# A change to a kernel

A Trainium2 kernel in raw Bass. Each change is traced through the code before it is run; then its result is given, and at the end why.

## The inputs

The reference program's inputs, by name, type and shape:

~~~text
r_gnn_feature: float32 [512, 128]
ids: int32 [512, 33]
tbl_0: float32 [12500, 128]
tbl_1: float32 [1000, 128]
tbl_2: float32 [1000, 128]
tbl_3: float32 [12500, 128]
tbl_4: float32 [1000, 128]
tbl_5: float32 [12500, 128]
tbl_6: float32 [1000, 128]
tbl_7: float32 [1000, 128]
tbl_8: float32 [1250, 128]
tbl_9: float32 [125000, 128]
tbl_10: float32 [1250, 128]
tbl_11: float32 [12500, 128]
tbl_12: float32 [1000, 128]
tbl_13: float32 [1000, 128]
tbl_14: float32 [1000, 128]
tbl_15: float32 [12500, 128]
tbl_16: float32 [12500, 128]
tbl_17: float32 [1000, 128]
tbl_18: float32 [1250, 128]
tbl_19: float32 [1000, 128]
tbl_20: float32 [1250, 128]
tbl_21: float32 [1250, 128]
tbl_22: float32 [1250, 128]
tbl_23: float32 [1250, 128]
tbl_24: float32 [1250, 128]
tbl_25: float32 [12500, 128]
tbl_26: float32 [12500, 128]
tbl_27: float32 [1250, 128]
tbl_28: float32 [1250, 128]
tbl_29: float32 [1250, 128]
tbl_30: float32 [1250, 128]
tbl_31: float32 [1250, 128]
tbl_32: float32 [1000, 128]
W_top1: float32 [384, 512]
b_top1: float32 [512]
W_top2: float32 [512, 256]
b_top2: float32 [256]
W_top3: float32 [256, 1]
L0_rec_attn_W: float32 [128, 128]
L0_rec_attn_b: float32 [128]
~~~

## The kernel

This version passes the check below. Parts that the changes do not touch are left out, as marked.

~~~python
from contextlib import ExitStack
import concourse.bass as bass
from concourse import mybir
F32 = mybir.dt.float32
I32 = mybir.dt.int32
ALU = mybir.AluOpType
ACT = mybir.ActivationFunctionType
AX = mybir.AxisListType
P = 128
FIELDS = 33
HOPS = FIELDS // 2
WIDE = FIELDS + HOPS
PAIRS = FIELDS * HOPS
CUT = HOPS * HOPS
HALVES = ((0, CUT), (CUT, PAIRS))
BATCH = 512
TILES = BATCH // P
QUADS = 4
STRIP = 32
STRIPS = P // STRIP
STEPS = P // QUADS
SIDE = FIELDS - 1
BAND = SIDE * WIDE
GROUP = P // SIDE
GPB = 3
ROWS = GROUP * GPB
POOLS = P // ROWS
LEFT_GROUPS = P // GROUP - POOLS * GPB
LEFT = LEFT_GROUPS * GROUP
POOL_N = POOLS + 1
CHUNK = 4
CHUNKS = STEPS // CHUNK
BUFFERS = 3
BANKF = 512
ROUNDS = 6
ROUND = QUADS * PAIRS // ROUNDS
SCALE = 100.0
POOL_AT = 8
TRANS_AT = 20
LAST = TILES - 1
L_POOL_AT = 25
STAGE_M = (0, 18, 28, STEPS)
L_BATCHES = STAGE_M[1] * QUADS // ROWS
TAIL_ROW = ROWS * L_BATCHES
TAIL_GROUPS = (P - TAIL_ROW) // GROUP
TAIL_POOLS = -(-TAIL_GROUPS // GPB)
EARLY_GROUPS = (STAGE_M[2] * QUADS - TAIL_ROW) // GROUP
TAIL_BEFORE = 2
MLP_CUT = LAST * P + TAIL_ROW + TAIL_BEFORE * ROWS
MLP_PARTS = ((LAST * P - P, LAST * P, 0), (LAST * P, MLP_CUT, 0), (0, 2 * P, P), (MLP_CUT, BATCH, MLP_CUT - LAST * P))
T2, T3A, T01, T3B = range(len(MLP_PARTS))
LAG = 2
TURN_AT = TRANS_AT + 1
TURNS = {TURN_AT + 2 * k: (2 * k, 2 * k + 1) for k in range(CHUNKS // 2)}
COPIES = {s + 1: chunks for s, chunks in TURNS.items()}
FIRST_RUN = 12
NEXT_AT = 8
AHEAD_AT = 24
FOLD_AT = POOL_AT - 2
FIRST_TURNS = {3: (2, 3), 6: (4, 5), 9: (6, 7)}
FIRST_COPIES = {2: 1, 5: 2, 6: 3, 8: 4, 9: 5, 11: 6, 12: 7}
OPENING = 2
LAST_FIELDS_AT = 18
HALF_ROWS = P // 2
H1, H2 = 512, 256
K1, C1, C2 = 3, H1 // P, H2 // P
def flat(tensor_ap, offset, dims):
    return bass.AP(tensor=tensor_ap.tensor, offset=offset, ap=dims)
def build(nc, gnn_cols, gnn_pairs, ids, table, w_top1, b_top1, w_top2, b_top2, w_top3, attn_w_cols, attn_b, out):
    band_dram = nc.dram_tensor("band_scratch", (P, BAND), F32, kind="Internal").ap()
    with ExitStack() as ctx:
        def sb(name, shape, dtype=F32):
            return ctx.enter_context(nc.sbuf_tensor(name, shape, dtype))
        def sem(name):
            return ctx.enter_context(nc.semaphore(name))
        idx_in = sb("idx_in", [P, P + TILES + 2], I32)
        idx = sb("idx", [P, P + TILES], I32)
        rows = sb("rows", [P, BUFFERS, STEPS, P])
# ... lines 79 to 96 left out
        tail_band = sb("tail_band", [P, TAIL_GROUPS, GROUP, WIDE])
# ... lines 98 to 109 left out
        x_ps = ctx.enter_context(nc.psum_tensor("x_ps", [P, 4, BANKF], F32))
        s_ps = ctx.enter_context(nc.psum_tensor("s_ps", [P, 2, BANKF], F32))
        m_ps = ctx.enter_context(nc.psum_tensor("m_ps", [P, 2, BANKF], F32))
# ... lines 113 to 134 left out
        col_ready = sem("col_ready")
        x_ready = sem("x_ready")
        fm_ready = sem("fm_ready")
        scores_done = sem("scores_done")
        max_ready = sem("max_ready")
        exp_done = sem("exp_done")
        inv_ready = sem("inv_ready")
        attn_ready = sem("attn_ready")
        band_stored = sem("band_stored")
        last_turned_stored = sem("last_turned_stored")
        pool_loaded = [sem(f"pool_loaded{i}") for i in range(2)]
        folded = sem("folded")
        tail_band_folded = sem("tail_band_folded")
        pool_done = sem("pool_done")
        pool_read = sem("pool_read")
        pool_summed = sem("pool_summed")
        layer1_done = sem("layer1_done")
        layer2_done = sem("layer2_done")
        layer3_done = sem("layer3_done")
        h1_ready = sem("h1_ready")
        h2_ready = sem("h2_ready")
        y_ready = sem("y_ready")
        gnn_layer_done = sem("gnn_layer_done")
        gnn_layer_read = sem("gnn_layer_read")
        h1_summed = sem("h1_summed")
        tail_band_loaded = [sem(f"tail_band_loaded{i}") for i in range(2)]
        y_stored = sem("y_stored")
        score_at = (BANKF - CUT, 0)
        all_scores = flat(s_ps[:, :, :], score_at[0], [[2 * BANKF, P], [1, PAIRS]])
        pool_per_batch = 16 * GROUP
        pool_per_tile = [pool_per_batch * (POOLS // 2 + 1), pool_per_batch * (POOLS // 2)]
        bands_per_stage = 16 * 2 * QUADS
        def turns_through(t, c):
            return OPENING + c if t == 0 else OPENING + CHUNKS * t + c + 1
        def pools_through(part):
            if part == T3A:
                return POOL_N * LAST + L_BATCHES + TAIL_BEFORE
            if part == T3B:
                return POOL_N * LAST + L_BATCHES + TAIL_POOLS
            return POOL_N * (MLP_PARTS[part][1] // P)
        def chunk(bank, c, pitch, n):
            return bank[:, c * pitch:c * pitch + n]
        def strip(ps, c):
            return ps[STRIP * c:STRIP * c + STRIP, :]
        def round_of(columns, slot, r):
            return flat(columns[:, :, :, :], QUADS * PAIRS * slot + ROUND * r, [[2 * QUADS * PAIRS, P], [1, ROUND]])
        def strip_of(weights, c):
            return weights[:, STRIP * c:STRIP * c + STRIP]
        def layer1_psum(part, c):
            n = MLP_PARTS[part][1] - MLP_PARTS[part][0]
            if part == T01:
                return chunk(m_ps[:, c // 2, :], c % 2, 2 * P, n)
            return chunk(x_ps[:, 3, :] if part in (T2, T3A) else m_ps[:, 1, :], c, P, n)
        def layer2_psum(part, c):
            n = MLP_PARTS[part][1] - MLP_PARTS[part][0]
            return chunk(x_ps[:, 0, :], c, 2 * P, n) if part == T01 else chunk(s_ps[:, 0, :], c, P, n)
        def layer3_psum(part):
            n = MLP_PARTS[part][1] - MLP_PARTS[part][0]
            return (x_ps[:, 1, :] if part == T01 else s_ps[:, 1, :])[0:1, 0:n]
        def hidden(h, part):
            start, end, at = MLP_PARTS[part]
            return h[:, :, at:at + end - start]
        def issue_bands(queue, stage, m0, m1, main=range(QUADS), turned_around=range(QUADS), done=band_stored):
            queue.wait_ge(attn_ready, stage + 1)
            for q in main:
                queue.dma_start(flat(band_dram, (QUADS * m0 + q) * BAND + 1,
                                     [[QUADS * BAND, m1 - m0], [WIDE + 1, SIDE], [1, HOPS]]),
                                attn[32 * q + m0:32 * q + m1, 0:SIDE * HOPS].rearrange("b (i k) -> b i k", k=HOPS)
                                ).then_inc(done, 16)
            for q in turned_around:
                queue.dma_start(flat(band_dram, (QUADS * m0 + q) * BAND + SIDE,
                                     [[QUADS * BAND, m1 - m0], [WIDE, HOPS]]),
                                attn[32 * q + m0:32 * q + m1, SIDE * HOPS:PAIRS],
                                allow_slow_non_contiguous=True).then_inc(done, 16)
        def issue_tail_bands(queue, stage):
            if stage == 1:
                queue.wait_ge(band_stored, bands_per_stage * (LAST + 2))
            else:
                queue.wait_ge(band_stored, bands_per_stage * (LAST + 3) - 16 * 2)
                queue.wait_ge(last_turned_stored, 16 * 2)
            first, end = ((0, EARLY_GROUPS), (EARLY_GROUPS, TAIL_GROUPS))[stage - 1]
            for r in range(GROUP):
                queue.dma_start(tail_band[r * SIDE:(r + 1) * SIDE, first:end, r, :],
                                flat(band_dram, (TAIL_ROW + GROUP * first + r) * BAND,
                                     [[WIDE, SIDE], [GROUP * BAND, end - first], [1, WIDE]])
                                ).then_inc(tail_band_loaded[stage - 1], 16)
        tail_banks = [x_ps[:, i, :] for i in range(4)] + [m_ps[:, 0, :]]
        block = ctx.enter_context(nc.Block())
        @block.sync
        def _(sp):
            sp.dma_start(idx_in[:, :], ids).then_inc(ids_loaded, 16)
            sp.dma_start(gnn_t[:, :], gnn_cols).then_inc(gnn_t_loaded, 16)
            sp.dma_start(attn_w_t[:, :], attn_w_cols).then_inc(attn_w_loaded, 16)
            sp.dma_start(gnn_z[:, :, :], gnn_pairs).then_inc(gnn_z_loaded, 16)
            def store_bands(stage, m0, m1):
                issue_bands(sp, stage, m0, m1)
                sp.wait_ge(band_stored, bands_per_stage * (stage + 1))
            def load_band(slot, free_at, row, groups=GPB):
                if free_at is not None:
                    sp.wait_ge(pool_done, free_at)
                for r in range(GROUP):
                    sp.dma_start(band[r * SIDE:(r + 1) * SIDE, slot, 0:groups, r, :],
                                 flat(band_dram, row * BAND + r * BAND,
                                      [[WIDE, SIDE], [GROUP * BAND, groups], [1, WIDE]])
                                 ).then_inc(pool_loaded[slot], 16)
            def load_bands(t):
                for k in range(2):
                    load_band(k, POOL_N * t if t else None, ROWS * k)
                with sp.Fori(1, POOLS // 2) as i:
                    for slot in range(2):
                        load_band(slot, 2 * i + (POOL_N * t + slot - 1), 2 * ROWS * i + ROWS * slot)
                load_band(0, POOL_N * t + POOLS - 1, POOLS * ROWS, LEFT_GROUPS)
                for slot in range(2):
                    sp.wait_ge(pool_loaded[slot], pool_per_tile[slot] * (t + 1))
            sp.wait_ge(zeros_cleared, 1)
            sp.dma_start(band_dram, zeros[:, :]).then_inc(bands_zeroed, 16)
            sp.wait_ge(bands_zeroed, 16)
            sp.wait_ge(bands_cleared, 2)
            for t in range(LAST):
                store_bands(t, 0, STEPS)
                load_bands(t)
            store_bands(LAST, STAGE_M[0], STAGE_M[1])
            for k in range(L_BATCHES):
                load_band(k % 2, POOL_N * LAST + max(k - 1, 0), ROWS * k)
            issue_bands(sp, LAST + 1, STAGE_M[1], STAGE_M[2])
            issue_tail_bands(sp, 1)
            issue_bands(sp, LAST + 2, STAGE_M[2], STAGE_M[3], turned_around=(0, 1))
            issue_tail_bands(sp, 2)
            sp.wait_ge(y_ready, len(MLP_PARTS))
            sp.dma_start(out.rearrange("b o -> o b"), y[:, :]).then_inc(y_stored, 16)
            sp.wait_ge(y_stored, 16)
        @block.gpsimd
        def _(pool):
            pool.memset(ident[:, :], 0.0).then_inc(ident_zero, 1)
            pool.wait_ge(ident_zero, 1)
            pool.affine_select(out=ident[:, :], in_=ident[:, :], compare_op=ALU.not_equal, fill=1.0, base=0,
                               pattern=[[-1, P]], channel_multiplier=1).then_inc(ident_ready, 1)
            pool.wait_ge(idx_ready, 2)
            def gather_rows(t, g, done):
                pool.indirect_dma_start(
                    rows[:, t % BUFFERS, g, :], None, table,
                    bass.IndirectOffsetOnAxis(ap=idx[:, STEPS * t + g:STEPS * t + g + 1], axis=0),
                ).then_inc(done, 16)
            def gather_last(t):
                pool.indirect_dma_start(
                    last_rows[:, t, :], None, table,
                    bass.IndirectOffsetOnAxis(ap=idx[:, P + t:P + t + 1], axis=0),
                ).then_inc(last_gathered[min(t, 1)], 16)
            def gather_group(t, g):
                gather_rows(t, g, gathered[t % BUFFERS][g // CHUNK])
            def wrap(t, c):
                pool.wait_ge(turn_copied, turns_through(t, c | 1))
                at = CHUNK * c * GROUP * WIDE
                pool.tensor_copy(flat(e_t[t % 2][:, :, :], at + FIELDS, [[P * WIDE, P], [WIDE, CHUNK * GROUP], [1, HOPS]]),
                                 flat(e_t[t % 2][:, :, :], at, [[P * WIDE, P], [WIDE, CHUNK * GROUP], [1, HOPS]])
                                 ).then_inc(wrapped, 1)
            def wraps(t, s):
                for c in COPIES.get(s, ()):
                    wrap(t, c)
            def fold(view, done):
                pool.tensor_tensor(view[:, :, 0:HOPS], view[:, :, 0:HOPS], view[:, :, FIELDS:WIDE],
                                   ALU.add).then_inc(done, 1)
            def fold_batch(slot, loaded):
                pool.wait_ge(pool_loaded[slot], loaded)
                fold(band[:, slot, :, :, :].rearrange("p g r w -> p (g r) w"), folded)
            def fold_next(t, k):
                if k < POOLS:
                    fold_batch(k % 2, pool_per_tile[k % 2] * t + pool_per_batch * (k // 2 + 1))
                else:
                    pool.wait_ge(pool_loaded[0], pool_per_tile[0] * (t + 1))
                    fold(band[:, 0, 0:LEFT_GROUPS, :, :].rearrange("p g r w -> p (g r) w"), folded)
            gather_last(0)
# ... lines 307 to 309 left out
            for s in range(STEPS):
                pool.wait_ge(scores_done, s + 1)
                if s < NEXT_AT - 1:
                    for g in range(FIRST_RUN + 3 * s, min(FIRST_RUN + 3 * s + 3, STEPS)):
# ... lines 314 to 323 left out
                if s == AHEAD_AT:
                    pool.memset(zeros[:, :], 0.0).then_inc(zeros_cleared, 1)
                    pool.memset(band[:, :, :, :, :], 0.0).then_inc(bands_cleared, 1)
                    pool.memset(tail_band[:, :, :, :], 0.0).then_inc(bands_cleared, 1)
            for t in range(1, LAST):
                for s in range(STEPS):
                    if s < AHEAD_AT or t + 2 < TILES:
                        pool.wait_ge(scores_done, STEPS * t + s + 1)
                    if s < AHEAD_AT:
                        gather_group(t + 1, STEPS - AHEAD_AT + s)
                    elif t + 2 < TILES:
                        if s == AHEAD_AT:
                            pool.wait_ge(pool_done, POOL_N * t)
                        gather_group(t + 2, s - AHEAD_AT)
                    if FOLD_AT <= s < FOLD_AT + POOL_N:
                        fold_next(t - 1, s - FOLD_AT)
                    wraps(t + 1, s)
            for k in range(POOL_N):
                fold_next(LAST - 1, k)
            for k in range(L_BATCHES):
                fold_batch(k % 2, pool_per_tile[k % 2] * LAST + pool_per_batch * (k // 2 + 1))
            for stage in range(2):
                if stage == 1:
                    issue_bands(pool, LAST + 2, STAGE_M[2], STAGE_M[3], main=(), turned_around=(2, 3),
                                done=last_turned_stored)
                pool.wait_ge(tail_band_loaded[stage], 16 * GROUP)
                lo, hi = ((0, EARLY_GROUPS), (EARLY_GROUPS, TAIL_GROUPS))[stage]
                fold(tail_band[:, lo:hi, :, :].rearrange("p g r w -> p (g r) w"), tail_band_folded)
        @block.tensor
        def _(pe):
            def pair_products(n, slot, first=False):
                pe.wait_ge(inner_ready, QUADS * n + QUADS)
                for r in range(ROUNDS):
                    if first and r < 4:
                        pe.wait_ge(gnn_layer_read, r + 1)
                    else:
                        pe.wait_ge(fm_ready, ROUNDS * n + (r - 3))
                    for c in range(STRIPS):
                        mm = pe.matmul(strip(x_ps[:, (ROUNDS * slot + r) % 4, 0:ROUND], c), strip_of(attn_w_t, c),
                                       round_of(inner, slot, r), start=True, stop=True)
                    mm.then_inc(x_ready, 1)
            def scores(n, slot, start=False, stop=False, reopened=False):
                pe.wait_ge(fm_ready, ROUNDS * n + ROUNDS)
                pe.wait_ge(col_ready, n + 1)
                for h in range(2):
                    lo, hi = HALVES[h]
                    for q in range(QUADS):
                        mm = pe.matmul(s_ps[32 * q:32 * q + 32, h, score_at[h]:score_at[h] + hi - lo],
                                       gnn_col[:, slot, q, :], fm[:, slot, q, lo:hi],
                                       start=start, stop=stop, skip_group_check=reopened)
                mm.then_inc(scores_done, 1)
            def turn_group(bank, t, g):
                at = g % CHUNK
                return pe.transpose(m_ps[:, bank, at * P:(at + 1) * P], rows[:, t % BUFFERS, g, :], ident[:, :])
            def turn_opening():
                pe.wait_ge(ident_ready, 1)
                pe.wait_ge(last_gathered[0], 16)
                pe.transpose(m_ps[:, 1, 0:P], last_rows[:, 0, :], ident[:, :])
                pe.wait_ge(first_gathered, 16)
                turn_group(0, 0, 0).then_inc(turned, 1)
            def turn_opening_rest():
                pe.wait_ge(gathered[0][0], 16 * (CHUNK - 1))
                pe.wait_ge(turn_copied, 1)
                for g in range(1, CHUNK):
                    mm = turn_group(0, 0, g)
                mm.then_inc(turned, 1)
            def turn_last_fields():
                pe.wait_ge(last_gathered[1], 16 * LAST)
                pe.wait_ge(turn_copied, turns_through(0, CHUNKS - 1))
                for t in range(1, TILES):
                    mm = pe.transpose(m_ps[:, 0, (t - 1) * P:t * P], last_rows[:, t, :], ident[:, :])
                mm.then_inc(turned, 1)
            def turn_chunks(t, chunks):
                pe.wait_ge(turn_copied, turns_through(t, chunks[0]) - 1)
                for c in chunks:
                    pe.wait_ge(gathered[t % BUFFERS][c], 16 * CHUNK * (t // BUFFERS + 1)
                               - (16 if t == BUFFERS and c == 0 else 0))
                    for g in range(CHUNK * c, CHUNK * c + CHUNK):
                        if len(chunks) == 1:
                            mm = turn_group(c % 2, t, g)
                        else:
                            at = (g - CHUNK * chunks[0]) * HALF_ROWS
                            for h in range(2):
                                lo, hi = HALF_ROWS * h, HALF_ROWS * (h + 1)
                                mm = pe.transpose(m_ps[:, h, at:at + HALF_ROWS], rows[lo:hi, t % BUFFERS, g, :],
                                                  ident[lo:hi, lo:hi])
                mm.then_inc(turned, len(chunks))
            def pool_group(bank, g, fields, bands, done):
                out = bank[:, g * GROUP * FIELDS:(g + 1) * GROUP * FIELDS]
                for c in range(STRIPS):
                    mm = pe.matmul(strip(out, c).rearrange("p (r w) -> p r w", w=FIELDS), strip_of(fields, c),
                                   bands[:, :, 0:FIELDS], start=True, stop=True)
                if done:
                    mm.then_inc(pool_done, 1)
            def pool_batch(t, row, ready, slot, read, groups=GPB):
                pe.wait_ge(folded, ready)
                if read is not None:
                    pe.wait_ge(pool_read, read)
                for g in range(groups):
                    pool_group(m_ps[:, slot, :], g, rows[:, t % BUFFERS, row + g, :], band[:, slot, g, :, :],
                               g == groups - 1)
            def pool_step(t, k):
                if k == 0 and t == LAST:
                    pe.wait_ge(pool_read, POOL_N * LAST)
                pool_batch(t, GPB * k, POOL_N * t + k + 1, k % 2, POOL_N * t + k - 1 if k >= 2 else None,
                           LEFT_GROUPS if k == POOLS else GPB)
            def mlp_layer1(part):
                pe.wait_ge(pool_summed, pools_through(part))
                if part == T2:
                    pe.wait_ge(w1_attn_loaded, 16)
                    pe.wait_ge(fm_ready, ROUNDS * STEPS * TILES)
                if part == T01:
                    pe.wait_ge(pool_read, POOL_N * LAST + L_BATCHES)
                for c in range(C1):
                    mm = pe.matmul(layer1_psum(part, c), w1[:, 1, c * P:(c + 1) * P],
                                   attn_out[:, MLP_PARTS[part][0]:MLP_PARTS[part][1]], start=True, stop=True)
                mm.then_inc(layer1_done, 1)
            def mlp_layer2(part, chunks=range(C2)):
                pe.wait_ge(h1_ready, part + 1)
                if part == T2:
                    pe.wait_ge(w23_loaded, 32)
                    pe.wait_ge(exp_done, LAST + 3)
                for c in chunks:
                    for k in range(C1):
                        mm = pe.matmul(layer2_psum(part, c), w2[:, k, c * P:(c + 1) * P],
                                       hidden(h1, part)[:, k, :], start=(k == 0), stop=(k == C1 - 1))
                    mm.then_inc(layer2_done, 1)
            def mlp_layer3(part):
                pe.wait_ge(h2_ready, C2 * (part + 1))
                if part > T2:
                    pe.wait_ge(y_ready, part)
                for k in range(C2):
                    mm = pe.matmul(layer3_psum(part), w3[:, k:k + 1], hidden(h2, part)[:, k, :],
                                   start=(k == 0), stop=(k == C2 - 1))
                mm.then_inc(layer3_done, 1)
            def gnn_layer(c):
                for k in (0, 2):
                    mm = pe.matmul(x_ps[:, c, :], w1[:, k, c * P:(c + 1) * P], gnn_t[:, :],
                                   start=(k == 0), stop=(k == 2))
                mm.then_inc(gnn_layer_done, 1)
            pe.wait_ge(gnn_t_loaded, 16)
            pe.wait_ge(w1_loaded, 32)
# ... lines 466 to 472 left out
            for t in range(TILES):
# ... lines 474 to 497 left out
                for s in range(POOL_AT + POOLS, STEPS):
# ... lines 499 to 504 left out
                    if s == TURN_AT and t > 0:
                        pe.wait_ge(pool_read, POOL_N * t)
                    if s in TURNS:
                        turn_chunks(t + 1, TURNS[s])
            base = STEPS * LAST
            for s in range(POOL_AT + POOLS, STEPS):
                pair_products(base + s, s % 2)
                if s - 1 in STAGE_M:
                    pe.wait_ge(exp_done, LAST + STAGE_M.index(s - 1))
                scores(base + s - 1, (s - 1) % 2, stop=s in STAGE_M, reopened=s - 1 >= STAGE_M[1])
                if s == POOL_AT + POOLS:
                    pool_step(LAST - 1, POOLS)
                if L_POOL_AT <= s < L_POOL_AT + L_BATCHES:
                    pool_step(LAST, s - L_POOL_AT)
            scores(STEPS * TILES - 1, 1, stop=True, reopened=True)
            mlp_layer1(T2)
            for g in range(TAIL_GROUPS):
                k = g // GPB
                if g == 0:
                    pe.wait_ge(tail_band_folded, 1)
                if g == TAIL_BEFORE * GPB:
                    mlp_layer2(T2)
                if k == 3 and g % GPB == 0:
                    mlp_layer3(T2)
                    mlp_layer1(T3A)
                    mlp_layer1(T01)
                    mlp_layer2(T3A)
                if g == EARLY_GROUPS:
                    mlp_layer2(T01, (0,))
                    pe.wait_ge(tail_band_folded, 2)
                if k == TAIL_POOLS - 1:
                    pe.wait_ge(pool_read, POOL_N * LAST + L_BATCHES - 1)
                pool_group(tail_banks[k], g % GPB, rows[:, LAST % BUFFERS, GPB * L_BATCHES + g, :], tail_band[:, g, :, :],
                           g % GPB == GPB - 1 or g == TAIL_GROUPS - 1)
            mlp_layer3(T3A)
            mlp_layer2(T01, (1,))
            mlp_layer1(T3B)
            mlp_layer3(T01)
            mlp_layer2(T3B)
            mlp_layer3(T3B)
        @block.scalar
        def _(act):
            def w1_part(k):
                return flat(w_top1, k * P * H1, [[H1, P], [1, H1]])
            act.dma_start(w1[:, 0, :], w1_part(0)).then_inc(w1_loaded, 16)
            act.dma_start(w1[:, 2, :], w1_part(2)).then_inc(w1_loaded, 16)
            act.dma_start(b1[:, :], b_top1.rearrange("(c p) -> p c", p=P),
                          allow_slow_non_contiguous=True).then_inc(biases_loaded, 16)
            act.dma_start(ab[:, :], attn_b.rearrange("(p o) -> p o", o=1)).then_inc(biases_loaded, 16)
            act.dma_start(b2[:, :], b_top2.rearrange("(c p) -> p c", p=P),
                          allow_slow_non_contiguous=True).then_inc(biases_loaded, 16)
            def relus(n, slot, stage=None, first=False):
                if not first:
                    act.wait_ge(scores_done, n - 1)
                for r in range(ROUNDS):
                    act.wait_ge(x_ready, ROUNDS * n + (r + 1))
                    act.activation(round_of(fm, slot, r), x_ps[:, (ROUNDS * slot + r) % 4, 0:ROUND],
                                   ACT.Relu, bias=ab[:, 0:1]).then_inc(fm_ready, 1)
                    if r == 1 and stage is not None:
                        exp_rows(stage)
            def exp_rows(stage):
                act.wait_ge(max_ready, stage + 1)
                if stage > 0:
                    act.wait_ge(attn_ready, stage)
                act.activation(exps[:, :], all_scores, ACT.Exp,
                               bias=neg_max[:, 0:1], accum_out=exp_sum[:, 0:1]).then_inc(exp_done, 1)
            def mlp_relu2(part):
                act.wait_ge(layer2_done, C2 * part + C2)
                for c in range(C2):
                    act.activation(hidden(h2, part)[:, c, :], layer2_psum(part, c), ACT.Relu,
                                   bias=b2[:, c:c + 1]).then_inc(h2_ready, 1)
            def mlp_out(part):
                act.wait_ge(layer3_done, part + 1)
                act.activation(y[0:1, MLP_PARTS[part][0]:MLP_PARTS[part][1]], layer3_psum(part),
                               ACT.Copy).then_inc(y_ready, 1)
            act.wait_ge(biases_loaded, 48)
            for c in range(C1):
                act.wait_ge(gnn_layer_done, c + 1)
                act.activation(h1_gnn[:, c, :], x_ps[:, c, :], ACT.Identity,
                               bias=b1[:, c:c + 1]).then_inc(gnn_layer_read, 1)
            act.dma_start(w1[:, 1, :], w1_part(1)).then_inc(w1_attn_loaded, 16)
            act.dma_start(w2[:, :, :], w_top2.rearrange("(k p) n -> p k n", p=P)).then_inc(w23_loaded, 16)
            act.dma_start(w3[:, :], w_top3.rearrange("(k p) o -> p (k o)", p=P),
                          allow_slow_non_contiguous=True).then_inc(w23_loaded, 16)
            for t in range(TILES):
                base = STEPS * t
                relus(base, 0, first=t == 0)
                relus(base + 1, 1, first=t == 0, stage=t - 1 if t > 0 else None)
                with act.Fori(1, 9 if t == LAST else 14) as i:
                    for j in range(2):
                        relus(2 * i + (base + j), j)
                for s in range(18 if t == LAST else 28, STEPS):
                    relus(base + s, s % 2,
                          stage=LAST + STAGE_M.index(s - 1) - 1 if t == LAST and s - 1 in STAGE_M else None)
            exp_rows(LAST + 2)
            for part in range(len(MLP_PARTS)):
                mlp_relu2(part)
                mlp_out(part)
        @block.vector
        def _(dve):
            def product(n, slot, t, m, first=False):
                if not first:
                    dve.wait_ge(x_ready, ROUNDS * n - ROUNDS)
                e = e_t[t % 2][:, :, :]
                at = m * (QUADS * WIDE)
                dve.tensor_tensor(
                    inner[:, slot, :, :].rearrange("p q (i k) -> p q i k", k=HOPS),
                    flat(e, at, [[P * WIDE, P], [WIDE, QUADS], [1, FIELDS], [0, HOPS]]),
                    flat(e, at + 1, [[P * WIDE, P], [WIDE, QUADS], [1, FIELDS], [1, HOPS]]),
                    ALU.mult).then_inc(inner_ready, QUADS)
            def gnn_at(t, m, which, n):
                return flat(gnn_z[:, :, :], 2 * P * t + m * (2 * QUADS) + which, [[2 * BATCH, P], [2, QUADS], [1, n]])
            def col_at(slot, m, n):
                return flat(gnn_col[:, :, :, :], slot * (QUADS * 32) + m, [[2 * QUADS * 32, P], [32, QUADS], [2, n]])
            def column(n, slot, t, m):
                dve.wait_ge(scores_done, n - 1)
                dve.tensor_copy(col_at(slot, m - 2, 2), gnn_at(t, m, 0, 2)).then_inc(col_ready, 1)
            def first_column(n, slot, t):
                if t > 0:
                    dve.wait_ge(scores_done, n - 1)
                    dve.tensor_copy(col_at(slot, STEPS - 2 + slot, 1), gnn_at(t, slot, 0, 1))
                dve.tensor_copy(col_at(slot, slot, 1), gnn_at(t, slot, 1, 1)).then_inc(col_ready, 1)
            def copy_groups(t, g0, bank, n_groups, count):
                dve.wait_ge(turned, count)
                src = m_ps[:, bank, (g0 % CHUNK) * P:(g0 % CHUNK + n_groups) * P]
                return dve.tensor_copy(flat(e_t[t % 2][:, :, :], g0 * GROUP * WIDE,
                                            [[P * WIDE, P], [WIDE, GROUP * n_groups], [1, SIDE]]),
                                       src.rearrange("p (b f) -> p b f", f=SIDE))
            def copy_both(t, g0, bank, n_groups, count):
                copy_groups(t, g0, bank, n_groups, count)
                src = m_ps[:, bank, (g0 % CHUNK) * P:(g0 % CHUNK + n_groups) * P]
                return dve.tensor_copy(flat(e_t[t % 2][:, :, :], g0 * GROUP * WIDE + FIELDS,
                                            [[P * WIDE, P], [WIDE, GROUP * n_groups], [1, HOPS]]),
                                       src.rearrange("p (b f) -> p b f", f=SIDE)[:, :, 0:HOPS])
            def copy_chunk(t, c):
                copy_both(t, CHUNK * c, c % 2, CHUNK, turns_through(t, c)).then_inc(turn_copied, 1)
            def copy_half(t, c):
                first, h = c - c % 2, c % 2
                n_rows = HALF_ROWS // SIDE
                dve.wait_ge(turned, turns_through(t, first + 1))
                at = (CHUNK * GROUP * first + n_rows * h) * WIDE
                src = m_ps[:, h, :].rearrange("p (g r f) -> p g r f", r=n_rows, f=SIDE)
                dims = [[P * WIDE, P], [GROUP * WIDE, 2 * CHUNK], [WIDE, n_rows]]
                done = dve.tensor_copy(flat(e_t[t % 2][:, :, :], at, dims + [[1, SIDE]]), src)
                if t == 0:
                    done = dve.tensor_copy(flat(e_t[t % 2][:, :, :], at + FIELDS, dims + [[1, HOPS]]),
                                           src[:, :, :, 0:HOPS])
                done.then_inc(turn_copied, 1)
            def last_field(t):
                return flat(e_t[t % 2][:, :, :], SIDE, [[P * WIDE, P], [WIDE, P]])
            def pool_sum(t, count, bank, row, n_rows):
                dve.wait_ge(pool_done, count)
                sums = pooled[:, 0:n_rows * FIELDS].rearrange("p (r w) -> p r w", w=FIELDS)
                dve.tensor_tensor(sums, bank[:, 0:n_rows * FIELDS].rearrange("p (r w) -> p r w", w=FIELDS),
                                  flat(e_t[t % 2][:, :, :], row * WIDE, [[P * WIDE, P], [WIDE, n_rows], [1, FIELDS]]),
                                  ALU.mult).then_inc(pool_read, 1)
                dve.wait_ge(pool_read, count)
                dve.tensor_reduce(flat(attn_out[:, :], t * P + row, [[BATCH, P], [1, n_rows]]),
                                  sums, AX.X, ALU.add).then_inc(pool_summed, 1)
                dve.wait_ge(pool_summed, count)
            def own_pool_sum(k):
                pool_sum(LAST, POOL_N * LAST + k + 1, m_ps[:, k % 2, :], ROWS * k, ROWS)
            def row_max(stage, steps):
                dve.wait_ge(scores_done, steps)
                if stage > 0:
                    dve.wait_ge(exp_done, stage)
                dve.tensor_reduce(neg_max[:, 0:1], all_scores, AX.X, ALU.max,
                                  negate=True).then_inc(max_ready, 1)
            def normalise(stage):
                dve.wait_ge(exp_done, stage + 1)
                dve.reciprocal(inv_sum[:, :], exp_sum[:, :]).then_inc(inv_ready, 1)
                dve.wait_ge(inv_ready, stage + 1)
                if stage > 0:
                    dve.wait_ge(band_stored, bands_per_stage * stage)
                dve.tensor_scalar(attn[:, :], exps[:, :], inv_sum[:, 0:1], SCALE, ALU.mult,
                                  ALU.mult).then_inc(attn_ready, 1)
            def mlp_relu1(part):
                start, end, _ = MLP_PARTS[part]
                if part == T01:
                    psum = m_ps[:, :, :].rearrange("p j n -> p (j n)").rearrange("p (c b) -> p c b", c=C1)
                else:
                    psum = (m_ps if part == T3B else x_ps)[:, 1 if part == T3B else 3, :].rearrange("p (c b) -> p c b", c=C1)
                dve.wait_ge(layer1_done, part + 1)
                dve.tensor_tensor(hidden(h1_sum, part), psum[:, :, 0:end - start],
                                  h1_gnn[:, :, start:end], ALU.add).then_inc(h1_summed, 1)
                dve.wait_ge(h1_summed, part + 1)
                dve.tensor_scalar(hidden(h1, part), hidden(h1_sum, part), 0.0, None, ALU.max).then_inc(h1_ready, 1)
            dve.wait_ge(ids_loaded, 16)
            dve.tensor_tensor(idx[:, P:P + TILES], idx_in[:, P:P + TILES],
                              flat(idx_in[:, :], P + TILES + 1, [[P + TILES + 2, P], [0, TILES]]),
                              ALU.add).then_inc(idx_ready, 1)
            dve.tensor_tensor(idx[:, 0:P], idx_in[:, 0:P],
# ... lines 697 to 711 left out
            for t in range(TILES):
                base = STEPS * t
                if t == 0:
                    for s in range(2, 14):
                        if s % CHUNK == 0:
                            dve.wait_ge(turn_copied, turns_through(0, min(s // CHUNK | 1, CHUNKS - 1) if s >= 2 * CHUNK else 1))
                        product(base + s, s % 2, t, s)
                        column(base + s, s % 2, t, s)
# ... lines 720 to 747 left out
                for s in range(TRANS_AT, STEPS):
# ... lines 749 to 752 left out
                    if t == 0 and s == TRANS_AT:
                        dve.wait_ge(turned, OPENING + CHUNKS)
                        dve.tensor_copy(last_t[:, :, :].rearrange("p t b -> p (t b)"),
                                        m_ps[:, 0, 0:LAST * P]).then_inc(turn_copied, 1)
                        dve.wait_ge(turn_copied, OPENING + CHUNKS)
                    if s == TURN_AT:
# ... lines 759 to 762 left out
            for s in range(20, STEPS):
# ... lines 764 to 766 left out
                column(base + s, s % 2, LAST, s)
                if s - LAG in STAGE_M:
                    normalise(LAST + STAGE_M.index(s - LAG) - 1)
                if s == 20:
                    pool_sum(LAST - 1, POOL_N * LAST, m_ps[:, 0, :], POOLS * ROWS, LEFT)
                if s >= L_POOL_AT + LAG:
                    own_pool_sum(s - LAG - L_POOL_AT)
            own_pool_sum(L_BATCHES - 1)
            row_max(LAST + 2, STEPS * TILES)
            mlp_relu1(T2)
            normalise(LAST + 2)
            for k in range(TAIL_POOLS):
                row = TAIL_ROW + k * ROWS
                pool_sum(LAST, POOL_N * LAST + L_BATCHES + k + 1, tail_banks[k], row, min(ROWS, P - row))
                if k == TAIL_BEFORE - 1:
                    mlp_relu1(T3A)
                    mlp_relu1(T01)
            mlp_relu1(T3B)
def kernel(**inputs):
    import numpy as np
    import concourse.bacc as bacc
    from concourse.bass_utils import run_bass_kernel_spmd
    nc = bacc.Bacc("TRN2", target_bir_lowering=False, num_devices=1)
    arrays, ap = {}, {}
    def given(name, a):
        a = np.ascontiguousarray(a)
        arrays[f"in_{name}"] = a
        ap[name] = nc.dram_tensor(f"in_{name}", a.shape, mybir.dt.from_np(a.dtype), kind="ExternalInput").ap()
    tables = [np.asarray(inputs[f"tbl_{f}"]) for f in range(FIELDS)]
    first_row = np.cumsum([0] + [t.shape[0] for t in tables])[:FIELDS].astype(np.int32)
    ids = np.asarray(inputs["ids"])
    by_group = ids[:, :SIDE].reshape(BATCH // GROUP, GROUP * SIDE).T
    of_last = ids[:, SIDE].reshape(TILES, P).T
    rows_of = np.stack([np.tile(first_row[:SIDE], GROUP), np.full(P, first_row[SIDE], np.int32)], axis=1)
    gnn = np.asarray(inputs["r_gnn_feature"])
    given("table", np.concatenate(tables, axis=0))
    given("ids", np.concatenate([by_group, of_last, rows_of], axis=1))
    given("gnn_cols", gnn.T)
    given("gnn_pairs", np.stack([np.zeros_like(gnn.T), gnn.T], axis=2))
    given("attn_w_cols", np.asarray(inputs["L0_rec_attn_W"]).T)
    for name in ("W_top1", "b_top1", "W_top2", "b_top2", "W_top3", "L0_rec_attn_b"):
        given(name, inputs[name])
    out = nc.dram_tensor("out_y", (BATCH, 1), F32, kind="ExternalOutput").ap()
    build(nc, ap["gnn_cols"], ap["gnn_pairs"], ap["ids"], ap["table"], ap["W_top1"], ap["b_top1"], ap["W_top2"],
          ap["b_top2"], ap["W_top3"], ap["attn_w_cols"], ap["L0_rec_attn_b"], out)
    result = run_bass_kernel_spmd(nc, [arrays], core_ids=[0])
    return result.results[0]["out_y"]
~~~

## The check

Each version is built for the chip and then run in the instruction-level simulator with its race detector on. The run must end, and the outputs must be finite and agree with the reference within bounds. A version can fail by a data race, a semaphore race, a deadlock, NaN or inf, wrong values, a read of memory that it has not written, or a refusal by the build. The simulator fills memory that was never written with NaN and refuses most reads of bytes that still belong to an earlier tile.

## Change 1, to the kernel above

~~~diff
--- before.py
+++ after.py
@@ -47,8 +47,8 @@
 EARLY_GROUPS = (STAGE_M[2] * QUADS - TAIL_ROW) // GROUP
 TAIL_BEFORE = 2
 MLP_CUT = LAST * P + TAIL_ROW + TAIL_BEFORE * ROWS
-MLP_PARTS = ((LAST * P - P, LAST * P, 0), (LAST * P, MLP_CUT, 0), (0, 2 * P, P), (MLP_CUT, BATCH, MLP_CUT - LAST * P))
-T2, T3A, T01, T3B = range(len(MLP_PARTS))
+MLP_PARTS = ((LAST * P - P, LAST * P, 0), (0, 2 * P, P), (LAST * P, MLP_CUT, 0), (MLP_CUT, BATCH, MLP_CUT - LAST * P))
+T2, T01, T3A, T3B = range(len(MLP_PARTS))
 LAG = 2
 TURN_AT = TRANS_AT + 1
 TURNS = {TURN_AT + 2 * k: (2 * k, 2 * k + 1) for k in range(CHUNKS // 2)}
@@ -141,10 +141,10 @@
         inv_ready = sem("inv_ready")
         attn_ready = sem("attn_ready")
         band_stored = sem("band_stored")
-        last_turned_stored = sem("last_turned_stored")
+        last_stored_by_act = sem("last_stored_by_act")
+        last_stored_by_pool = sem("last_stored_by_pool")
         pool_loaded = [sem(f"pool_loaded{i}") for i in range(2)]
         folded = sem("folded")
-        tail_band_folded = sem("tail_band_folded")
         pool_done = sem("pool_done")
         pool_read = sem("pool_read")
         pool_summed = sem("pool_summed")
@@ -158,6 +158,7 @@
         gnn_layer_read = sem("gnn_layer_read")
         h1_summed = sem("h1_summed")
         tail_band_loaded = [sem(f"tail_band_loaded{i}") for i in range(2)]
+        last_loaded_by_pool = sem("last_loaded_by_pool")
         y_stored = sem("y_stored")
         score_at = (BANKF - CUT, 0)
         all_scores = flat(s_ps[:, :, :], score_at[0], [[2 * BANKF, P], [1, PAIRS]])
@@ -184,7 +185,7 @@
             n = MLP_PARTS[part][1] - MLP_PARTS[part][0]
             if part == T01:
                 return chunk(m_ps[:, c // 2, :], c % 2, 2 * P, n)
-            return chunk(x_ps[:, 3, :] if part in (T2, T3A) else m_ps[:, 1, :], c, P, n)
+            return chunk({T2: x_ps[:, 3, :], T3A: x_ps[:, 1, :], T3B: m_ps[:, 1, :]}[part], c, P, n)
         def layer2_psum(part, c):
             n = MLP_PARTS[part][1] - MLP_PARTS[part][0]
             return chunk(x_ps[:, 0, :], c, 2 * P, n) if part == T01 else chunk(s_ps[:, 0, :], c, P, n)
@@ -206,18 +207,16 @@
                                      [[QUADS * BAND, m1 - m0], [WIDE, HOPS]]),
                                 attn[32 * q + m0:32 * q + m1, SIDE * HOPS:PAIRS],
                                 allow_slow_non_contiguous=True).then_inc(done, 16)
-        def issue_tail_bands(queue, stage):
-            if stage == 1:
-                queue.wait_ge(band_stored, bands_per_stage * (LAST + 2))
-            else:
-                queue.wait_ge(band_stored, bands_per_stage * (LAST + 3) - 16 * 2)
-                queue.wait_ge(last_turned_stored, 16 * 2)
-            first, end = ((0, EARLY_GROUPS), (EARLY_GROUPS, TAIL_GROUPS))[stage - 1]
-            for r in range(GROUP):
-                queue.dma_start(tail_band[r * SIDE:(r + 1) * SIDE, first:end, r, :],
-                                flat(band_dram, (TAIL_ROW + GROUP * first + r) * BAND,
-                                     [[WIDE, SIDE], [GROUP * BAND, end - first], [1, WIDE]])
-                                ).then_inc(tail_band_loaded[stage - 1], 16)
+        def load_tail_band(queue, stage, r, done):
+            first, end = ((0, EARLY_GROUPS), (EARLY_GROUPS, TAIL_GROUPS))[stage]
+            queue.dma_start(tail_band[r * SIDE:(r + 1) * SIDE, first:end, r, :],
+                            flat(band_dram, (TAIL_ROW + GROUP * first + r) * BAND,
+                                 [[WIDE, SIDE], [GROUP * BAND, end - first], [1, WIDE]])
+                            ).then_inc(done, 16)
+        def wait_last_bands(queue):
+            queue.wait_ge(band_stored, bands_per_stage * (LAST + 2) + 16 * 3)
+            queue.wait_ge(last_stored_by_act, 16 * 3)
+            queue.wait_ge(last_stored_by_pool, 16 * 2)
         tail_banks = [x_ps[:, i, :] for i in range(4)] + [m_ps[:, 0, :]]
         block = ctx.enter_context(nc.Block())
         @block.sync
@@ -257,9 +256,13 @@
             for k in range(L_BATCHES):
                 load_band(k % 2, POOL_N * LAST + max(k - 1, 0), ROWS * k)
             issue_bands(sp, LAST + 1, STAGE_M[1], STAGE_M[2])
-            issue_tail_bands(sp, 1)
-            issue_bands(sp, LAST + 2, STAGE_M[2], STAGE_M[3], turned_around=(0, 1))
-            issue_tail_bands(sp, 2)
+            sp.wait_ge(band_stored, bands_per_stage * (LAST + 2))
+            for r in range(GROUP):
+                load_tail_band(sp, 0, r, tail_band_loaded[0])
+            issue_bands(sp, LAST + 2, STAGE_M[2], STAGE_M[3], main=(0, 1), turned_around=(0,))
+            wait_last_bands(sp)
+            for r in (0, 1):
+                load_tail_band(sp, 1, r, tail_band_loaded[1])
             sp.wait_ge(y_ready, len(MLP_PARTS))
             sp.dma_start(out.rearrange("b o -> o b"), y[:, :]).then_inc(y_stored, 16)
             sp.wait_ge(y_stored, 16)
@@ -342,13 +345,10 @@
                 fold_next(LAST - 1, k)
             for k in range(L_BATCHES):
                 fold_batch(k % 2, pool_per_tile[k % 2] * LAST + pool_per_batch * (k // 2 + 1))
-            for stage in range(2):
-                if stage == 1:
-                    issue_bands(pool, LAST + 2, STAGE_M[2], STAGE_M[3], main=(), turned_around=(2, 3),
-                                done=last_turned_stored)
-                pool.wait_ge(tail_band_loaded[stage], 16 * GROUP)
-                lo, hi = ((0, EARLY_GROUPS), (EARLY_GROUPS, TAIL_GROUPS))[stage]
-                fold(tail_band[:, lo:hi, :, :].rearrange("p g r w -> p (g r) w"), tail_band_folded)
+            issue_bands(pool, LAST + 2, STAGE_M[2], STAGE_M[3], main=(), turned_around=(2, 3), done=last_stored_by_pool)
+            wait_last_bands(pool)
+            for r in (2, 3):
+                load_tail_band(pool, 1, r, last_loaded_by_pool)
         @block.tensor
         def _(pe):
             def pair_products(n, slot, first=False):
@@ -427,6 +427,19 @@
                     pe.wait_ge(pool_read, POOL_N * LAST)
                 pool_batch(t, GPB * k, POOL_N * t + k + 1, k % 2, POOL_N * t + k - 1 if k >= 2 else None,
                            LEFT_GROUPS if k == POOLS else GPB)
+            def tail_group(g):
+                k = g // GPB
+                fields = rows[:, LAST % BUFFERS, GPB * L_BATCHES + g, :]
+                out = tail_banks[k][:, (g % GPB) * GROUP * FIELDS:(g % GPB + 1) * GROUP * FIELDS]
+                for c in range(STRIPS):
+                    sums = strip(out, c).rearrange("p (r w) -> p r w", w=FIELDS)
+                    pe.matmul(sums, strip_of(fields, c), tail_band[:, g, :, 0:FIELDS], start=True, stop=False)
+                for c in range(STRIPS):
+                    sums = strip(out, c).rearrange("p (r w) -> p r w", w=FIELDS)
+                    mm = pe.matmul(sums[:, :, 0:HOPS], strip_of(fields, c), tail_band[:, g, :, FIELDS:WIDE],
+                                   start=False, stop=True)
+                if g % GPB == GPB - 1 or g == TAIL_GROUPS - 1:
+                    mm.then_inc(pool_done, 1)
             def mlp_layer1(part):
                 pe.wait_ge(pool_summed, pools_through(part))
                 if part == T2:
@@ -443,6 +456,8 @@
                 if part == T2:
                     pe.wait_ge(w23_loaded, 32)
                     pe.wait_ge(exp_done, LAST + 3)
+                if part == T01:
+                    pe.wait_ge(pool_read, POOL_N * LAST + L_BATCHES + 1)
                 for c in chunks:
                     for k in range(C1):
                         mm = pe.matmul(layer2_psum(part, c), w2[:, k, c * P:(c + 1) * P],
@@ -518,28 +533,24 @@
                     pool_step(LAST, s - L_POOL_AT)
             scores(STEPS * TILES - 1, 1, stop=True, reopened=True)
             mlp_layer1(T2)
-            for g in range(TAIL_GROUPS):
-                k = g // GPB
-                if g == 0:
-                    pe.wait_ge(tail_band_folded, 1)
-                if g == TAIL_BEFORE * GPB:
+            mlp_layer1(T01)
+            pe.wait_ge(tail_band_loaded[0], 16 * GROUP)
+            for g in range(EARLY_GROUPS):
+                if g == GPB * 3:
                     mlp_layer2(T2)
-                if k == 3 and g % GPB == 0:
-                    mlp_layer3(T2)
-                    mlp_layer1(T3A)
-                    mlp_layer1(T01)
-                    mlp_layer2(T3A)
-                if g == EARLY_GROUPS:
-                    mlp_layer2(T01, (0,))
-                    pe.wait_ge(tail_band_folded, 2)
-                if k == TAIL_POOLS - 1:
-                    pe.wait_ge(pool_read, POOL_N * LAST + L_BATCHES - 1)
-                pool_group(tail_banks[k], g % GPB, rows[:, LAST % BUFFERS, GPB * L_BATCHES + g, :], tail_band[:, g, :, :],
-                           g % GPB == GPB - 1 or g == TAIL_GROUPS - 1)
+                tail_group(g)
+            mlp_layer2(T01, (0,))
+            mlp_layer1(T3A)
+            mlp_layer3(T2)
+            mlp_layer2(T01, (1,))
+            pe.wait_ge(tail_band_loaded[1], 16 * 2)
+            pe.wait_ge(last_loaded_by_pool, 16 * 2)
+            for g in range(EARLY_GROUPS, TAIL_GROUPS):
+                tail_group(g)
+            mlp_layer2(T3A)
+            mlp_layer3(T01)
+            mlp_layer1(T3B)
             mlp_layer3(T3A)
-            mlp_layer2(T01, (1,))
-            mlp_layer1(T3B)
-            mlp_layer3(T01)
             mlp_layer2(T3B)
             mlp_layer3(T3B)
         @block.scalar
@@ -597,6 +608,7 @@
                     relus(base + s, s % 2,
                           stage=LAST + STAGE_M.index(s - 1) - 1 if t == LAST and s - 1 in STAGE_M else None)
             exp_rows(LAST + 2)
+            issue_bands(act, LAST + 2, STAGE_M[2], STAGE_M[3], main=(2, 3), turned_around=(1,), done=last_stored_by_act)
             for part in range(len(MLP_PARTS)):
                 mlp_relu2(part)
                 mlp_out(part)
@@ -683,7 +695,7 @@
                 if part == T01:
                     psum = m_ps[:, :, :].rearrange("p j n -> p (j n)").rearrange("p (c b) -> p c b", c=C1)
                 else:
-                    psum = (m_ps if part == T3B else x_ps)[:, 1 if part == T3B else 3, :].rearrange("p (c b) -> p c b", c=C1)
+                    psum = {T2: x_ps[:, 3, :], T3A: x_ps[:, 1, :], T3B: m_ps[:, 1, :]}[part].rearrange("p (c b) -> p c b", c=C1)
                 dve.wait_ge(layer1_done, part + 1)
                 dve.tensor_tensor(hidden(h1_sum, part), psum[:, :, 0:end - start],
                                   h1_gnn[:, :, start:end], ALU.add).then_inc(h1_summed, 1)
@@ -775,12 +787,12 @@
             row_max(LAST + 2, STEPS * TILES)
             mlp_relu1(T2)
             normalise(LAST + 2)
+            mlp_relu1(T01)
             for k in range(TAIL_POOLS):
                 row = TAIL_ROW + k * ROWS
                 pool_sum(LAST, POOL_N * LAST + L_BATCHES + k + 1, tail_banks[k], row, min(ROWS, P - row))
-                if k == TAIL_BEFORE - 1:
+                if k == TAIL_BEFORE:
                     mlp_relu1(T3A)
-                    mlp_relu1(T01)
             mlp_relu1(T3B)
 def kernel(**inputs):
     import numpy as np
~~~

### Trace

1. Hunks in order.
- `MLP_PARTS`: T01 becomes part 1 and T3A part 2. The slots in `h1`/`h2` keep their offsets.
- Semaphores: `last_turned_stored` and `tail_band_folded` go; `last_stored_by_act`, `last_stored_by_pool` and `last_loaded_by_pool` come.
- `layer1_psum`: T3A moves from `x_ps` bank 3 to bank 1.
- `load_tail_band` and `wait_last_bands` replace `issue_tail_bands`.
- SP: last-stage stores shrink to three; last tail loads to r = 0, 1.
- Pool: two tail folds go; two stores and two tail loads remain.
- PE: new `tail_group`, a wait in layer 2 of T01, a new tail order.
- ACT: three last-stage stores.
- DVE: T3A's psum view, and T01's relu before the tail pools.

2. Constants: `TAIL_ROW` = 72, `TAIL_GROUPS` = 14, `EARLY_GROUPS` = 10, `TAIL_POOLS` = 5, `MLP_CUT` = 480. T3A has 96 columns and T3B 32. `POOL_N * LAST` = 33, `L_BATCHES` = 6, `bands_per_stage` = 128.

3. Are all eight last-stage stores issued once? SP has main 0, 1 and turned 0; ACT main 2, 3 and turned 1; Pool turned 2, 3. That is 3 + 3 + 2 = 8, no overlap. `band_stored` reaches 640 after stage 4 and 640 + 48 = 688 at the end. `wait_last_bands` asks for 688, 48 and 32, the full totals. The Trainium skill's DMA page says only the full increment means that all data landed, so partial counts prove nothing; here each wait is on a full total, and the SP wait for 640 precedes its further increments. No ambiguous count.

4. Can `attn` change under those stores? Each issuer waits `queue.wait_ge(attn_ready, stage + 1)`, that is 6. `normalise(LAST + 2)` waits for `band_stored` 640 before its write and is the last writer. Nothing overwrites `attn` afterwards.

5. Tail loads. Stage 0 reads DRAM rows 72 to 111, stored by stage 4 (m 18 to 27); last-stage stores write rows 112 to 127, so they may overlap in time. Stage 1 starts at row 72 + 40 + r and follows `wait_last_bands` on both queues. SP loads r = 0, 1 (32 counts) and Pool r = 2, 3 (32 on another semaphore). PE waits for both.

6. Who wrote the off-diagonal zeros in `tail_band`? The Pool memset, counted in `bands_cleared`, for which SP waits at 2 before any store from `attn`. Pool's own loads come after `band_stored` 688, itself after that wait. PE follows the load semaphores. Stage-1 loads touch groups 10 to 13 while PE reads 0 to 9: disjoint. Pool no longer writes the buffer after the memset.

7. Does `tail_group` reproduce the fold? The old code added columns 33:49 into 0:16 and multiplied 0:33. The new code multiplies 0:33 with `start=True, stop=False`, then adds the product of 33:49 into `sums[:, :, 0:HOPS]` with `start=False`. By linearity that is equal. Strip c occupies quadrant c. Per the Trainium skill's PSUM page, a starting matmul clears the bits of the bank in its quadrants and sets those it writes; the starts for the other strips lie in other quadrants, so the bit is still set and the second matmul adds. Group g + 1 starts only after group g is finished. The wide operand is 4 × 33 columns, the narrow one 4 × 16 strided, within 512.

8. Is the accumulation group closed? The `stop=True` matmul covers 16 of each 33 columns. The PSUM page says `last_mm` has no observable hardware effect, so values are unaffected. The group check could see columns 16 to 32 as open if it tracks by element rather than by zero region. The `skip_group_check` on reopened scores shows that such a check exists; its granularity is not printed. This remains a residual risk, not a finding.

9. PE banks before the tail. Layer 1 of T2 writes x3 after `fm_ready` 768, so ACT has read all `x_ps` rounds. Layer 1 of T01 writes m0 and m1 after `pool_read` 39, so the six own pools are read, and needs `pool_summed` 22 for its inputs. Early groups 0 to 8 go to x0, x1, x2. Group 9 enters x3 only after `mlp_layer2(T2)` waits `h1_ready` 1, which follows DVE's read of x3.

10. Can layer 2 of T01 hit x0 while DVE reads it? The new `pe.wait_ge(pool_read, POOL_N * LAST + L_BATCHES + 1)` is 40, tail pool 0 read. Chunk 1 uses columns 256 to 511 of x0; ACT reads the bank only at `layer2_done` 4, after both chunks. No collision.

11. T3A in x1: layer 1 waits `pool_summed` 33 + 6 + 2 = 41, so tail pool 1 is read and the 96 inputs exist. Layer 3 of T01 later writes x1, after layer 2 of T3A waited `h1_ready` 3; DVE has finished x1.

12. Tail pool 4 in m0: the old `pool_read` wait is gone, but T01's layer 2 already waited `h1_ready` 2, so DVE has read both m banks. T3B's layer 1 in m1 relies on that too. Groups 10 and 11 extend x3; DVE reads it at `pool_done` 43, after group 11.

13. `s_ps`: layer 2 of T2 waits `exp_done` 6. Layer 2 of T3A rewrites bank 0 after layer 3 of T2 waited `h2_ready` 2. T3B follows layer 3 of T3A, which waited 6. In bank 1, layer 3 of T3A waits `y_ready` 2; layer 3 of T3B waits 3.

14. Part order. Layer 1 is T2, T01, T3A, T3B on PE and DVE. Layer-2 increments come as 2 for T2, 2 for T01, 2 for T3A, 2 for T3B, matching ACT's 2, 4, 6, 8. Layer 3 follows the same order.

15. Is there a cycle? DVE does T2, `normalise`, T01, pools 0, 1, 2, T3A, pools 3, 4, T3B. Pools 0 to 2 need groups 0 to 8, issued before `mlp_layer2(T01, (0,))`. PE's wait for 41 needs only pools 0 and 1. ACT's stores need `attn_ready` 6, which needs `exp_done` 6 already issued and stage 4 stored. SP, ACT and Pool each issue before waiting on the others. None closes a loop.

16. Slot reuse in `h1`: T3A overwrites T2's columns 0 to 95. DVE waits `layer1_done` 3, and that matmul is issued after layer 2 of T2; the skill's TensorE page states that matmuls complete in order. In `h2`, T3A's writes wait `layer2_done` 6, after layer 3 of T2.

17. Weighing: counts, banks and coverage all agree, and no certain fault appears. The riskiest new access is T01's layer 2 into x0, closed by the `pool_read` 40 wait; the partly stopped group of step 8 is the remaining doubt. The forecast is a pass.

Verdict before the run: it passes the check (chance of passing: 80 in 100).

### Result

The version passed the check. It also gave the right result on a Trainium2 chip.

## Why change 1 passed

A near version failed with a data race:

~~~text
PsumBankConflict: PSUM bank conflict (core 0): PE WRITE(x_ps) and the earlier DVE READ(x_ps) both use PSUM bank 3, partitions 0-31, and nothing orders them: the earlier instruction is DVE instruction #407 and engine PE is only synchronized with DVE instructions through #404.
Prior Instruction I-8903 : DVE TensorTensor wait:S[layer1_done]>=1 out=[dt.float32@h1_sum_set:[[1536, 128], [384, 4], [1, 128]]] in=[dt.float32@x_ps_set+1536:[[2048, 128], [1, 512]], dt.float32@h1_gnn_set+256:[[2048, 128], [512, 4], [1, 128]]] op=AluOpType.add  update:S[h1_summed]++1
[cut]
~~~

From that version to this one:

~~~diff
--- before.py
+++ after.py
@@ -537,6 +537,7 @@
             pe.wait_ge(tail_band_loaded[0], 16 * GROUP)
             for g in range(EARLY_GROUPS):
+                if g == GPB * 3:
+                    mlp_layer2(T2)
                 tail_group(g)
-            mlp_layer2(T2)
             mlp_layer2(T01, (0,))
             mlp_layer1(T3A)
~~~

The place where the near version broke is PSUM bank x3. `layer1_psum` puts T2's layer-1 sums in `x_ps[:, 3, :]`, and DVE reads them in `mlp_relu1(T2)`. `tail_banks[3]` is the same bank, and the first tail group to use it is g = 9, since 9 // GPB = 3 and EARLY_GROUPS is 10.

In this version `if g == GPB * 3: mlp_layer2(T2)` comes before `tail_group(9)`. It runs `pe.wait_ge(h1_ready, part + 1)`, that is 1. DVE raises `h1_ready` only after waiting for `h1_summed`, which the bank-3 read increments. So PE's write follows that read.

The near version called `mlp_layer2(T2)` after the loop. Its message names the DVE read: `wait:S[layer1_done]>=1`, input `x_ps_set+1536` (3 × 512) and `h1_gnn_set+256` (T2's first column). The PE writer is not identified; it is likely strip 0 of group 9, the first tail write to bank 3, on partitions 0-31. `tail_band_loaded[0]` orders the loads, not this read.

The old kernel called `mlp_layer2(T2)` at g = 6, also before group 9. The rule, from the message, is that two engines' accesses to one bank and partitions need an order. The Trainium skill's PSUM page makes such an overlap a hardware error; the near version on a chip is not run.

The trace in hindsight. Step 9 decided it: group 9 enters x3 only after `h1_ready` 1, exactly what the near version lacked. Step 17 ranked the x0 write as riskiest, but the near run shows x3 breaking when its wait moves; x0 without the `pool_read` 40 wait is not run.

False words: step 1, "two stores and two tail loads remain": the two stores were on Pool before, but the two loads are new there. Step 6, "Pool no longer writes the buffer after the memset": its own r = 2, 3 DMAs write `tail_band`; only its compute writes ended.

The pass settles step 8's doubt: the simulator accepted the partly stopped group, and the chip result was right too. The `pool_read`, `pool_summed` and `pool_done` counts in steps 9 to 12 take the earlier tiles' pool sums as given, and most of those calls stand in left-out lines.

To carry over. When layer or tail work is reordered on PE, find for each reused PSUM bank the first new write and check that a wait covering the other engine's last read stands before it, not merely later in the same sequence.
